# Gated mixture of shared and routed experts updating a diffusing field

A Trainium2 kernel in Tile, and a series of changes to it. Each change is traced through the code, then its result is given.

The kernel sorts 128 batches by expert into units of four slots and computes two shared experts, five items of sixteen slots and nine smaller groups. Matrix operands are split into a high and a low float32r part, and `unit` forms its products from seven plain or combined operands on the tensor engine. Expert outputs go through the DRAM tile `eo_d`, from which `load_gate` and `load_eo` gather each batch's rows; gate weights then mix them with the shared outputs and the `xn` rows before the diffusion step. Background work for the scalar, vector and GpSimd engines and the DMA queues is hung on numbered hooks inside each item. Matmuls and the DMAs issued through `dma` keep program order, and so do the `vec`, `act` and `gps` operations while `in_order` is on; Tile orders everything else from reads and writes and hands out the slots of each tag.

## The inputs

The reference program's inputs, by name, type and shape:

~~~text
x: float32 [128, 64, 256]
itok_B_0_2: int32 [128]
condB_zX: float32 [128]
condB_zY: float32 [128]
condB_zR: float32 [128]
L0_cond_wi: float32 [5, 256, 1024]
L0_cond_wo: float32 [5, 1024, 256]
L0_cond_swi: float32 [2, 256, 1024]
L0_cond_swo: float32 [2, 1024, 256]
L0_cond_g1: float32 [768, 256]
L0_cond_g2: float32 [256, 3]
~~~

## The kernel

This version passes the check below. Parts that the changes do not touch are left out, as marked.

~~~python
from contextlib import ExitStack
import concourse.bass as bass
import concourse.tile as tile
from concourse import mybir
from concourse._compat import with_exitstack
from concourse.masks import make_identity
F32 = mybir.dt.float32
F32R = mybir.dt.float32r
I32 = mybir.dt.int32
AF = mybir.ActivationFunctionType
ALU = mybir.AluOpType
AX = mybir.AxisListType
SP = mybir.EngineType.SP
P = 128
B, S, D, F = 128, 64, 256, 1024
NE = 5
NF = F // P
NQ = NF // 2
NB = 4
NU = B // NB + NE * (NB - 1) // NB
NSLOT = NU * NB
NQUAD = (B // NB - 3 * NE + 3) // 4
NPAIR = (B // NB - NE + 2) // 2
NBIG = NPAIR - 2 * NQUAD
NSURE = B // NB + 1 - 2 * NPAIR
HALF = NBIG - 1
UH = 2 * NPAIR + NSURE - 1
GROUPS = [(2 * NB * g, 2 * NB) for g in range(2 * NQUAD, NPAIR)] + [(u * NB, NB) for u in range(2 * NPAIR, UH)]
GROUPS.insert(HALF, (UH * NB, NB // 2))
NRUN = len(GROUPS)
GROUPS += [(u * NB, NB) for u in range(UH, NU)]
NG = len(GROUPS)
ST = 4
NT = S // ST
NP = NT // 2
N = ST * B
LAG = 2
EI = 100
NWARM = 8
# ... lines 40 to 42 left out
def cond_resid_kernel(ctx: ExitStack, tc: tile.TileContext, xg, xs, xn, itok, z, we, ws, g1, g2, out):
    nc = tc.nc
    const = ctx.enter_context(tc.tile_pool(name="const", bufs=1))
    wpool = ctx.enter_context(tc.tile_pool(name="wpool", bufs=8))
    win = ctx.enter_context(tc.tile_pool(name="win", bufs=2))
    pool4 = ctx.enter_context(tc.tile_pool(name="pool4", bufs=25))
    small = ctx.enter_context(tc.tile_pool(name="small", bufs=16))
    opool = ctx.enter_context(tc.tile_pool(name="opool", bufs=4))
    ppool = ctx.enter_context(tc.tile_pool(name="ppool", bufs=6, space=bass.MemoryType.PSUM))
    pseed = ctx.enter_context(tc.tile_pool(name="pseed", bufs=2, space=bass.MemoryType.PSUM))
    dram = ctx.enter_context(tc.tile_pool(name="dram", bufs=1, space=bass.MemoryType.DRAM))
    eo_d = dram.tile([NSLOT * NT, ST * D], F32, name="eo_d")
    sh_d = dram.tile([4, P, ST * D], F32, name="sh_d")
    wo_d = [dram.tile([P, 2 * 2 * D], F32, name=f"wo_d{i}") for i in range(2 * NQ)]
    wi_d = [dram.tile([P, 2, 7, P], F32, name=f"wi_d{i}") for i in range(2 * NQ)]
    def psum(name):
        return ppool.tile([P, 512], F32, tag="ps", name=name)
    def seeded(name):
        return pseed.tile([P, 512], F32, tag="pb", name=name)
    def slot4(name, dtype=F32R):
        return pool4.tile([P, 2, 512], dtype, tag="t4", name=name)
    def slot2(name, dtype=F32):
        return small.tile([P, 512], dtype, tag="s2", name=name)
    def mm(out_ap, lhsT, rhs, start, stop):
        tc.keep_in_program_order(
            nc.tensor.matmul(out_ap, lhsT=lhsT, rhs=rhs, start=start, stop=stop, skip_group_check=True)
        )
    class Ordered:
        on = False
        def __init__(self, engine):
            self.engine = engine
        def __getattr__(self, name):
            call = getattr(self.engine, name)
            def keep(*args, **kwargs):
                ins = call(*args, **kwargs)
                return tc.keep_in_program_order(ins) if Ordered.on else ins
            return keep
    vec, act, gps = (Ordered(engine) for engine in (nc.vector, nc.scalar, nc.gpsimd))
    def in_order(on):
        Ordered.on = on
    def dma(dst, src):
        tc.keep_in_program_order(nc.sync.dma_start(dst, src))
    def split(dst_hi, dst_lo, src, lo_eng):
        act.activation(dst_hi, src, AF.Copy)
        lo_eng.tensor_tensor(dst_lo, src, dst_hi.bitcast(F32), ALU.subtract)
    wsr, wop, wip = {}, {}, {}
    def load_ws(u, c0=0, c1=512):
        if u not in wsr:
            wsr[u] = slot4(f"wsr{u}", F32)
        e, q = divmod(u, NQ)
        dma(wsr[u][:, :, c0:c1], ws[e, :, 2 * q : 2 * q + 2, c0:c1])
    def slotw(name, shape, dtype):
        return wpool.tile(shape, dtype, tag="wo", name=name)
    def load_raw(u, src):
        wsr[u] = slotw(f"wsr{u}", [P, 2, 512], F32)
        dma(wsr[u], src)
    def split_wo(u):
        wop[u] = slotw(f"wo{u}", [P, 2, 2, D], F32R)
        split(wop[u][:, :, 0, :], wop[u][:, :, 1, :], wsr[u][:, :, 256:512], vec)
    def flat_wo(u):
        return wop[u].rearrange("p a b c -> p (a b c)").bitcast(F32)
    def keep_wo(u):
        dma(wo_d[u], flat_wo(u))
    def load_wo(u):
        wop[u] = slotw(f"wo{u}", [P, 2, 2, D], F32R)
        dma(flat_wo(u), wo_d[u])
# ... lines 109 to 118 left out
    def split_wi(u, parts=(0, 1)):
        r = wsr[u]
        if 0 in parts:
            wip[u] = win.tile([P, 2, 7, P], F32R, tag="w", name=f"wi{u}")
# ... lines 123 to 128 left out
    def keep_wi(u):
        dma(wi_d[u], wip[u].bitcast(F32))
    def load_wi(n, q):
        u = (n % 2) * NQ + q
        w = win.tile([P, 2, 7, P], F32R, tag="w", name=f"wi{n}_{q}")
        dma(w.bitcast(F32), wi_d[u])
        wip[n * NQ + q] = w
    xraw, xop, xsum = {}, {}, {}
    def load_x(p, order=((0, 0), (1, 0), (0, 1), (1, 1))):
        for k, l in order:
            xraw[p, k, l] = slot2(f"xr{p}_{k}{l}")
            dma(xraw[p, k, l], xs[2 * p + l, :, k, :])
    def by_batch(ap):
        return ap.rearrange("p (j s) -> p j s", s=S)
    def sum_x(p, i, eng):
        b11, b12, b21, b22 = (xraw[p, k, l] for k in range(2) for l in range(2))
        like = by_batch if p >= EI else (lambda ap: ap)
        x = xsum[p, i] = slot2(f"xt{p}_{i}")
        a, b = {
            T1: lambda: (b12, b11),
            T2: lambda: (b22, like(xsum[p, T1])),
            T3: lambda: (b22, b12),
            T4: lambda: (b21, like(xsum[p, T2])),
        }[i]()
        eng.tensor_tensor(like(x), a, b, ALU.subtract)
    def split_x(p, i, eng):
        src = {B11: (0, 0), B21: (1, 0), B22: (1, 1)}
        src = xraw[(p,) + src[i]] if i in src else xsum[p, i]
        x = xop[p, i] = slot4(f"x{p}_{i}")
        like = by_batch if p >= EI and i in (B11, B21, B22) else (lambda ap: ap)
        split(like(x[:, 0, :]), like(x[:, 1, :]), src, eng)
    def behind(first, dst, load):
        gps.tensor_copy(dst[..., 0:1], first[..., 0:1])
        load()
    def load_ws_behind(first, u, c0, c1):
        if u not in wsr:
            wsr[u] = slot4(f"wsr{u}", F32)
        behind(first, wsr[u][:, 0, c0:c1], lambda: load_ws(u, c0, c1))
# ... lines 167 to 179 left out
    idle = small.tile([P, 512], mybir.dt.bfloat16, tag="s2", name="idle")
# ... lines 181 to 185 left out
    it_i = const.tile([P, 1], I32, name="it_i")
    nc.gpsimd.dma_start(it_i, itok)
    zt = const.tile([P, 3], F32, name="zt")
    g1t = opool.tile([P, ST + 2, D], F32, tag="yb", name="g1t")
    g2t = const.tile([P, 2, 3], F32, name="g2t")
    ident = const.tile([P, P], F32, name="ident")
    tab = const.tile([1, NSLOT + NU + 1], I32, name="tab")
    gidx = const.tile([P, NT], I32, name="gidx")
    gone = const.tile([P, 1], I32, name="gone")
    def order_batches():
        make_identity(nc, ident)
        tri = const.tile([P, P], F32, name="tri")
# ... lines 198 to 201 left out
        ones = const.tile([P, P], F32, name="ones")
# ... lines 203 to 210 left out
        io_i = const.tile([P, NSLOT], I32, name="io_i")
        gps.iota(io_i, pattern=[[1, NSLOT]], base=0, channel_multiplier=0)
        io = const.tile([P, NSLOT], F32, name="io")
        vec.tensor_copy(io, io_i)
        bc_i = const.tile([P, 1], I32, name="bc_i")
        gps.iota(bc_i, pattern=[[0, 1]], base=0, channel_multiplier=1)
        bc = const.tile([P, 1], F32, name="bc")
        vec.tensor_copy(bc, bc_i)
        it = const.tile([P, 1], F32, name="it")
        vec.tensor_copy(it, it_i)
        vec.tensor_scalar(it, it, 0.0, float(NE - 1), ALU.max, ALU.min)
        oh = const.tile([P, NE], F32, name="oh")
# ... lines 223 to 227 left out
        rank = const.tile([P, NE], F32, name="rank")
        vec.tensor_copy(rank, pm[:, 0:NE])
        cnt = const.tile([P, NE], I32, name="cnt")
        vec.tensor_scalar(cnt, pm[:, NE : 2 * NE], float(NB - 1), None, ALU.add)
        cntb = const.tile([P, NE], I32, name="cntb")
        vec.tensor_scalar(cntb, cnt, -NB, None, ALU.bitwise_and)
        size = const.tile([P, 4, NE], F32, name="size")
        upto = const.tile([P, 4, NE], F32, name="upto")
# ... lines 236 to 248 left out
        base = const.tile([P, 4 * NE + 1], F32, name="base")
        vec.memset(base[:, 0:1], 0.0)
        vec.tensor_reduce(base[:, 1:], part, AX.X, ALU.add)
        shift = const.tile([P, 4, NE], F32, name="shift")
# ... lines 253 to 257 left out
        inside = const.tile([P, 3, NE], F32, name="inside")
# ... lines 259 to 263 left out
        slot = const.tile([P, 1], F32, name="slot")
        vec.tensor_reduce(slot, rank, AX.X, ALU.add)
        gf = const.tile([P, NT], F32, name="gf")
        slot16 = const.tile([P, 1], F32, name="slot16")
# ... lines 268 to 271 left out
        own = const.tile([P, NSLOT], F32, name="own")
# ... lines 273 to 276 left out
        ge = [const.tile([1, NU], F32, name=f"ge{i}") for i in range(4)]
        gt = const.tile([1, NU], F32, name="gt")
# ... lines 279 to 298 left out
    def clear_spare():
        zero = pool4.tile([P, ST * D], F32, tag="t4", name="zero")
        gps.memset(zero, 0.0)
        r0, r1 = UH * NB * NT, NSLOT * NT
        for r in range(r0, r1, P):
            n = min(P, r1 - r)
            dma(eo_d[r : r + n, :], zero[:n, :])
    graw, gw, gxr, gx, gval = {}, {}, {}, {}, {}
    spare = {}
    def own(g, key, make):
        if g < NRUN:
            return make()
        if key not in spare:
            spare[key] = make()
        return spare[key]
    def group_tile(g, shape, dtype, name):
        pool, tag = (pool4, "t4") if GROUPS[g][1] > NB else (small, "s2")
        return own(g, name, lambda: pool.tile(shape, dtype, tag=tag, name=f"{name}{g}"))
    def load_batches(s0, n, dst):
        for j0 in range(0, n, NB):
            _, vals = nc.values_load_multi_w_load_instructions(
                tab[0:1, s0 + j0 : s0 + j0 + NB], engines=(SP,), min_val=0, max_val=B - 1,
                skip_runtime_bounds_check_because="the table's entries are bounded on the chip",
            )
            for j in range(min(NB, n)):
                dma(dst(j0 + j), xg[bass.ds(vals[j], 1), :, :].rearrange("o p k -> p (o k)"))
    def load_group_x(g):
        s0, n = GROUPS[g]
        xr = gxr[g] = group_tile(g, [P, n, 2 * S], F32, "gxr")
        load_batches(s0, n, lambda j: xr[:, j, :])
    def expert_of(slot):
        u = slot // NB
        return nc.values_load(
            tab[0:1, NSLOT + u : NSLOT + u + 1], engines=(SP,), min_val=0, max_val=NE - 1,
            skip_runtime_bounds_check_because="the table's entries are bounded on the chip",
        )
    def group_expert(g):
        gval[g] = expert_of(GROUPS[g][0])
    def load_fours(n):
        s0 = (n - EI) * 4 * NB
        gval[n] = expert_of(s0)
        if n == EI:
            load_we(n, 0)
        xr = [opool.tile([P, ST + 2, D], F32, tag="yb", name=f"xr{n}_{l}") for l in range(2)]
        xr = [t.rearrange("p r d -> p (r d)")[:, 0 : 4 * S * NB].rearrange("p (j c) -> p j c", c=2 * S) for t in xr]
        load_batches(s0, 4 * NB, lambda j: xr[j // (2 * NB)][:, j % (2 * NB), :])
        for k in range(2):
            for l in range(2):
                xraw[n, k, l] = xr[l][:, :, k * S : (k + 1) * S]
    def load_we(n, q):
        load_raw(n * NQ + q, we[bass.ds(gval[n], 1), :, 2 * q : 2 * q + 2, :].rearrange("o p f c -> p (o f) c"))
    def load_group_w(g):
        group_expert(g)
        for h in range(NQ):
            r = own(g, ("raw", h), lambda: slot4(f"gwr{g}_{h}", F32))
            dma(r, we[bass.ds(gval[g], 1), :, 2 * h : 2 * h + 2, :].rearrange("o p f c -> p (o f) c"))
            graw[g, 2 * h], graw[g, 2 * h + 1] = r[:, 0, :], r[:, 1, :]
    def load_group(g):
        load_group_w(g)
        load_group_x(g)
    def load_first_group():
        load_group_x(0)
        group_expert(0)
        for f in range(NF):
            graw[0, f] = slot2(f"gwr0_{f}")
            dma(graw[0, f], we[bass.ds(gval[0], 1), :, f, :].rearrange("o p c -> p (o c)"))
    def split_group_x(g):
        hi = group_tile(g, [P, 2, GROUPS[g][1], S], F32R, "gxh")
        lo = group_tile(g, [P, 2, GROUPS[g][1], S], F32R, "gxl")
        src = gxr.pop(g).rearrange("p j (k s) -> p k j s", k=2)
        act.activation(hi, src, AF.Copy)
        gps.tensor_tensor(lo, src, hi.bitcast(F32), ALU.subtract)
        gx[g] = (hi.rearrange("p k j s -> p k (j s)"), lo.rearrange("p k j s -> p k (j s)"))
    def split_group_w(g, f):
        w = own(g, ("w", f), lambda: slot4(f"gw{g}_{f}"))
        split(w[:, 0, :], w[:, 1, :], graw[g, f], vec)
        gw[g, f] = w
    eot, yb, sh = {}, {}, {}
    wgt = const.tile([P, 3], F32, name="wgt")
    cz = const.tile([P, 3], F32, name="cz")
    gate_in = {}
    def gather(dst, src, idx):
        nc.gpsimd.indirect_dma_start(
            out=dst, out_offset=None, in_=src, in_offset=bass.IndirectOffsetOnAxis(ap=idx, axis=0)
        )
    def load_eo(t):
        eot[t] = pool4.tile([P, ST * D], F32, tag="t4", name=f"eo{t}")
        gather(eot[t], eo_d[:, :], gidx[:, t : t + 1])
    def load_y(t):
        yb[t] = opool.tile([P, ST + 2, D], F32, tag="yb", name=f"yb{t}")
        dma(yb[t][:, 2:, :], xn[:, t * ST : (t + 1) * ST, :])
    def load_gate():
        eog = small.tile([P, D], F32, tag="s2", name="eog")
        gather(eog, eo_d.rearrange("r (s d) -> (r s) d", d=D)[:, :], gone)
        gate_in["eo"] = eog
    def load_sh(t):
        for j in range(2):
            sh[t, j] = pool4.tile([P, ST, D], F32, tag="t4", name=f"sh{t}_{j}")
            dma(sh[t, j].rearrange("p s d -> p (s d)"), sh_d[2 * t + j])
    def load_row():
        row = gate_in["row"] = small.tile([P, 2, D], F32, tag="s2", name="row")
        for j in range(2):
            dma(row[:, j, :], sh_d[j, :, 0:D])
    def gate_shared():
        g = gate_in["s"] = small.tile([P, 4, P], F32, tag="s2", name="gis")
# ... lines 404 to 411 left out
    def gate_expert():
        g = gate_in["e"] = small.tile([P, 2, P], F32, tag="s2", name="gie")
# ... lines 414 to 419 left out
    def gate_hidden(src, blocks, name):
        ph = psum(name)
        for m in range(2):
            for i, block in enumerate(blocks):
                rhs = gate_in[src][:, i, :]
                mm(ph[:, m * P : (m + 1) * P], g1t[:, block, m * P : (m + 1) * P], rhs, i == 0, i == len(blocks) - 1)
        return ph[:, 0 : 2 * P]
    def gate_hidden_s():
        gate_in["hs"] = small.tile([P, 2 * P], F32, tag="s2", name="ghs")
        vec.tensor_copy(gate_in["hs"], gate_hidden("s", range(2, 6), "pgs"))
    def gate_hidden_e():
        gh = gate_in["h"] = small.tile([P, 2, P], F32, tag="s2", name="gh")
        flat = gh.rearrange("p m c -> p (m c)")
        vec.tensor_tensor(flat, gate_hidden("e", range(2), "pge"), gate_in["hs"], ALU.add)
        vec.tensor_scalar(flat, flat, 0.0, None, ALU.max)
    def gate_weights():
# ... lines 436 to 438 left out
        nmx = const.tile([P, 1], F32, name="nmx")
        lg = const.tile([P, 3], F32, name="lg")
# ... lines 441 to 444 left out
        sm = const.tile([P, 1], F32, name="sm")
# ... lines 446 to 448 left out
    def step_factors():
        vec.tensor_add(cz[:, 0:1], zt[:, 0:1], zt[:, 1:2])
        vec.tensor_scalar(cz[:, 0:1], cz[:, 0:1], -2.0, 1.0, ALU.mult, ALU.add)
        vec.tensor_add(cz[:, 0:1], cz[:, 0:1], zt[:, 2:3])
        vec.tensor_scalar(cz[:, 1:2], zt[:, 2:3], -1.0, None, ALU.mult)
        vec.tensor_scalar(cz[:, 2:3], zt[:, 1:2], 2.0, None, ALU.mult)
    def add_y(t, src, j, rows):
        y = yb[t][:, 2 + rows[0] : 2 + rows[-1] + 1, :]
        vec.scalar_tensor_tensor(y, src, wgt[:, j : j + 1], y, ALU.mult, ALU.add)
    def start_y(t, half):
        e = eot[t].rearrange("p (s d) -> p s d", d=D)
        add_y(t, e[:, 2 * half : 2 * half + 2, :], 0, (2 * half, 2 * half + 1))
    def halo(t):
        if t == 0:
            act.activation(yb[0][:, 1:2, :], yb[0][:, 3:4, :], AF.Copy)
        else:
            act.activation(yb[t][:, 0:2, :], yb[t - 1][:, ST : ST + 2, :], AF.Copy)
    dif = {}
    def half_rows(t, half):
        if t == 0:
            return (2, 2) if half == 0 else (4, 1)
        if t == NT - 1:
            return (1, 2) if half == 0 else (3, 1)
        return (1 + 2 * half, 2)
    def edges(dst, c, eng):
        if eng is act:
            act.activation(dst[..., 0 : D : D - 1], c[..., 1 : D - 1 : D - 3], AF.Copy, scale=2.0)
        else:
            eng.tensor_scalar(dst[..., 0 : D : D - 1], c[..., 1 : D - 1 : D - 3], 2.0, None, ALU.mult)
    def diffuse_a(t, half, eng=gps, edge=gps):
        y = yb[t]
        r0, n = half_rows(t, half)
        c = y[:, r0 : r0 + n, :]
        a, b, q = (small.tile([P, 2, D], F32, tag="s2", name=f"l{k}{t}_{r0}") for k in "abq")
        dif[t, half] = a[:, :n, :], b[:, :n, :], q[:, :n, :], c
        act.activation(q[:, :n, :], c, AF.Identity, bias=cz[:, 0:1], scale=cz[:, 1:2])
        eng.tensor_tensor(a[:, :n, 1 : D - 1], c[:, :, 0 : D - 2], c[:, :, 2:D], ALU.add)
        edges(a[:, :n, :], c, edge)
        eng.tensor_tensor(b[:, :n, :], y[:, r0 - 1 : r0 - 1 + n, :], y[:, r0 + 1 : r0 + 1 + n, :], ALU.add)
    def diffuse_b(t, half, step):
        a, b, q, c = dif[t, half]
        if step == 0:
            vec.tensor_mul(q, q, c)
        elif step == 1:
            vec.scalar_tensor_tensor(q, a, zt[:, 0:1], q, ALU.mult, ALU.add)
        else:
            vec.scalar_tensor_tensor(q, b, zt[:, 1:2], q, ALU.mult, ALU.add)
            diffuse_end(t, half)
    def diffuse_end(t, half):
        a, b, q, c = dif.pop((t, half))
        r0, n = half_rows(t, half)
        s0 = ST * t + r0 - 2
        dma(out[:, s0 : s0 + n, :], q)
    ha, hb, accs, late = {}, {}, {}, []
    def tokens(n):
        return n if n >= EI else n // 2
    def product(dst, w, i, x, start, stop):
        for j, (wp, xp) in enumerate(((0, 0), (0, 1), (1, 0))):
            mm(dst, w[:, wp, i, :], x[:, xp, :], start and j == 0, stop and j == 2)
    def hidden(store, key, src):
        h = slot4(f"h{key[0]}_{key[1]}{'ab'[store is hb]}")
        act.activation(h[:, 0, :], src, AF.Relu)
        vec.scalar_tensor_tensor(h[:, 1, :], src, 0.0, h[:, 0, :].bitcast(F32), ALU.max, ALU.subtract)
        store[key] = h
    def run(work):
        for w in work:
            w()
    def finish_late():
        run(late)
        late.clear()
    def unit(n, q, gaps, hooks):
# ... lines 520 to 522 left out
        pa = psum(f"pa{n}_{q}")
        pb = seeded(f"pb{n}_{q}")
        product(pa, w, A11, xop[p, B11], True, False)
        act.activation(pb, pa, AF.Copy)
        finish_late()
        run(gaps[0])
        run(hooks[0])
        product(pb, w, S2, xop[p, T2], False, False)
        product(pa, w, A12, xop[p, B21], False, True)
        u2 = slot2(f"u2_{n}_{q}")
        act.activation(u2, pb, AF.Copy)
        hidden(ha, (n, f), pa)
        run(gaps[1])
        run(hooks[1])
        product(pb, w, S3, xop[p, T3], False, False)
        pd = psum(f"pd{n}_{q}")
        product(pd, w, S1, xop[p, T1], True, False)
        u3 = slot2(f"u3_{n}_{q}")
        act.activation(u3, pb, AF.Copy)
        c22 = slot2(f"c22_{n}_{q}")
        vec.tensor_tensor(c22, pd, u3, ALU.add)
        run(gaps[2])
        run(hooks[2])
        product(pb, w, A22, xop[p, T4], False, True)
        product(pd, w, S4, xop[p, B22], False, True)
        hidden(hb, (n, f + 1), c22)
        soon = n < 2 or n >= EI
        for is_sum in (soon, not soon):
            if is_sum:
                vec.tensor_tensor(pd, pd, u2, ALU.add)
            else:
                hidden(ha, (n, f + 1), pb)
        late.append(lambda: hidden(hb, (n, f), pd))
        run(hooks[3])
    def plain_weights(u, raw):
        w = slot4(f"wi_plain{u}").rearrange("p h c -> p (h c)").rearrange("p (h f c) -> p h f c", h=2, f=2)
        split(w[:, 0, :, :], w[:, 1, :, :], raw[:, :, 0:256], vec)
        return w
    def plain_tile(n, q, l, w, x, bank, apart=False):
        ps = [bank(f"pu{n}_{q}{l}{f}") for f in range(2)]
        todo = [(k, j, wp, xp) for k in range(2) for j, (wp, xp) in enumerate(((0, 0), (0, 1), (1, 0)))]
        order = [(f, *t) for f in range(2) for t in todo] if apart else [(f, *t) for t in todo for f in range(2)]
        for f, k, j, wp, xp in order:
            mm(ps[f], w[:, wp, f, k * P : (k + 1) * P], x[k][:, xp, :], k + j == 0, k == 1 and j == 2)
        return [lambda f=f: hidden((ha, hb)[l], (n, 2 * q + f), ps[f]) for f in range(2)]
    def plain_units():
        x12 = slot4("x12")
        w = []
        def weights(u):
            w.append(plain_weights(u, wsr[u]))
        def tile(u, l, bank=psum):
            return plain_tile(0, u, l, w[u], (xop[0, B11], xop[0, B21]) if l == 0 else (x12, xop[0, B22]), bank)
        split_x(0, B11, vec)
        weights(0)
# ... lines 577 to 586 left out
        sum_wi(2, gps)
        wide, narrow = tile_a(0, 0)
        run(tile(1, 0))
        run(wide)
        split_wo(1)
        keep_wo(1)
# ... lines 593 to 599 left out
        split_x(0, T3, vec)
        run(narrow)
    def row_work(n, l, i, fs, wide):
        store = (ha, hb)[l]
        u0 = n * NQ if n >= EI else n % 2 * NQ
        def one(f):
            key = n, l, i
            if key not in accs:
                accs[key] = ppool.tile([P, 2, D], F32, tag="ps", name=f"acc{n}_{l}{i}")
            h, wo = store[n, f], wop[u0 + f // 2][:, f % 2, :, :]
            cols = slice(i * P, (i + 1) * P)
            if wide and n == 2 * NP - 1:
                for j in range(2):
                    mm(accs[key][:, 0, :], h[:, 0, cols], wo[:, j, :], f == 0 and j == 0, False)
            elif wide:
                mm(accs[key], h[:, 0, cols], wo, f == 0, False)
            else:
                mm(accs[key][:, 0, :], h[:, 1, cols], wo[:, 0, :], False, f == NF - 1)
                if f == NF - 1:
                    evacuate(n, l, i)
        return [lambda f=f: one(f) for f in fs]
    def tile_a(n, q):
        fs = (2 * q, 2 * q + 1)
        if n == 2 * NP - 1:
            return [[w for f in fs for i in range(ST) for w in row_work(n, 0, i, (f,), wide)] for wide in (True, False)]
        return [[w for i in range(ST) for w in row_work(n, 0, i, fs, wide)] for wide in (True, False)]
    def tile_b(n, rows, fs=range(NF)):
        return [[w for i in rows for w in row_work(n, 1, i, fs, wide)] for wide in (True, False)]
    def evacuate(n, l, i):
        acc = accs.pop((n, l, i))
        if n >= EI:
            o = small.tile([P, D], F32, tag="s2", name=f"eo{n}_{l}{i}")
            act.activation(o, acc[:, 0, :], AF.Copy)
            vec.tensor_add(o, acc[:, 1, :], o)
            r0 = ((n - EI) * 4 * NB + l * 2 * NB) * S + i * P
            dma(eo_d.rearrange("r (s d) -> (r s) d", d=D)[r0 : r0 + P, :], o)
        elif n < 2:
            if i == 0:
                sh[l, n] = pool4.tile([P, ST, D], F32, tag="t4", name=f"sh{l}_{n}")
# ... lines 639 to 641 left out
            if i == ST - 1:
                dma(sh_d[2 * l + n], sh.pop((l, n)).rearrange("p s d -> p (s d)"))
        else:
            t = n // 2 * 2 + l
            for half in (0,) if n == 2 * NP - 1 else (1, 0):
                add_y(t, acc[:, half, :], 1 + n % 2, (i, i))
    def item(n, before, bg):
        last, first = n == 2 * NP - 1, n == 0
        for q in range(NQ):
            hooks = [bg.get((q, j), []) for j in range(4)]
            if first and q < 2:
                gaps = None
            elif q == 0:
                gaps = before
            else:
                wide, narrow = tile_a(n, q - 1)
                gaps = [wide[:5], wide[5:], narrow]
            if first and q == 0:
                plain_units()
            elif last and q == NQ - 1:
                end_unit(n, gaps, hooks)
            elif not first or q > 1:
                unit(n, q, gaps, hooks)
        if last:
            return None
        wide, narrow = tile_a(n, NQ - 1)
        run(row_work(n, 1, 0, range(NF - 2), True))
        finish_late()
        run(wide)
        run(narrow)
        run(bg.get((NQ, 0), []))
        rest = row_work(n, 1, 0, (NF - 2, NF - 1), True)
        w1, _ = tile_b(n, (1,))
        run(rest + w1 + tile_b(n, (0, 1))[1])
        run(bg.get((NQ, 1), []))
        wide, narrow = tile_b(n, (2, 3))
        return [wide[: len(wide) // 2], wide[len(wide) // 2 :], narrow]
    last_raw, last_op = {}, {}
    def load_last(n):
        q, p = NQ - 1, n // 2
        last_raw["w"] = slot4("w_last", F32)
        dma(last_raw["w"][:, :, 0:256], ws[n % 2, :, 2 * q : 2 * q + 2, 0:256])
        last_raw["x"] = slot2("x_last")
        dma(last_raw["x"], xs[2 * p + 1, :, 0, :])
    def split_last_w(n):
        last_op["w"] = plain_weights("_last", last_raw["w"])
    def split_last_x(n):
        x = last_op["x"] = slot4("x12_last")
        split(x[:, 0, :], x[:, 1, :], last_raw["x"], vec)
    def diagonals():
        d = slot2("diag")
        last_op["d"] = [d[:, i * P : (i + 1) * P] for i in range(3)]
        for dst, f in zip(last_op["d"], (zt[:, 0:1], zt[:, 1:2], cz[:, 2:3])):
            act.activation(dst, ident, AF.Copy, scale=f)
    def end_unit(n, gaps, hooks):
# ... lines 697 to 700 left out
        run(out_a)
        for g in gaps:
            run(g)
        for h in hooks:
            run(h)
        for i in range(ST):
            for wide in (True, False):
                run(row_work(n, 0, i, (2 * q, 2 * q + 1), wide))
        diffuse_a(t - 1, 0, vec, act)
        out_b = plain_tile(n, q, 1, w, (last_op["x"], xop[p, B22]), psum, True)
# ... lines 711 to 713 left out
        for i in range(2):
            run(row_work(n, 1, i, range(NF - 2), True))
        diffuse_a(t - 1, 1, vec, act)
        halo(t)
        for step in range(3):
            diffuse_b(t - 1, 1, step)
        for i in range(2):
            run(row_work(n, 1, i, (NF - 2, NF - 1), True))
            run(row_work(n, 1, i, range(NF), False))
        diffuse_a(t, 0, vec, act)
        diffuse_b(t, 0, 0)
        run(row_work(n, 1, 2, range(NF), True))
        run(row_work(n, 1, 2, range(NF), False))
        diffuse_b(t, 0, 1)
        diffuse_b(t, 0, 2)
        b, c = y[:, ST, :], y[:, ST + 1, :]
        dx, dy, dyy = last_op["d"]
        qb, qc = (small.tile([P, D], F32, tag="s2", name=f"end_q{k}") for k in "bc")
        lb, lc = (psum(f"lin_{k}")[:, 0:D] for k in "bc")
        def beside(dst, row, stop=False):
            mm(dst[:, 1:D], dx, row[:, 0 : D - 1], False, False)
            mm(dst[:, 0 : D - 1], dx, row[:, 1:D], False, False)
            mm(dst[:, 0 : D : D - 1], dx, row[:, 1 : D - 1 : D - 3], False, stop)
        act.activation(qb, b, AF.Identity, bias=cz[:, 0:1], scale=cz[:, 1:2])
        diffuse_a(t, 1, vec, act)
        vec.tensor_mul(qb, qb, b)
        run(row_work(n, 1, 3, range(NF), True))
        run(row_work(n, 1, 3, range(NF), False))
        mm(lb, dy, y[:, ST - 1, :], True, False)
        mm(lc, dyy, b, True, False)
# ... lines 744 to 750 left out
        diffuse_b(t, 1, 2)
        vec.tensor_tensor(qc, lc, qc, ALU.add)
        nc.scalar.dma_start(out[:, S - 1, :], qc)
        vec.tensor_tensor(qb, lb, qb, ALU.add)
        nc.sync.dma_start(out[:, S - 2, :], qb)
    hbuf, gacc, total = {}, {}, []
    def up(g, f):
        w, (xh, xl), cols = gw[g, f], gx[g], GROUPS[g][1] * S
        ps = own(g, ("up", f % 2), lambda: (seeded if f % 2 and cols == 512 else psum)(f"up{g}_{f}"))
        todo = [(k, wp, xx) for k in range(2) for wp, xx in ((0, xh), (0, xl), (1, xh))]
        for i, (k, wp, xx) in enumerate(todo):
            mm(ps[:, :cols], w[:, wp, k * P : (k + 1) * P], xx[:, k, :], i == 0, i == len(todo) - 1)
        hi = own(g, ("h", f), lambda: slot2(f"gh{g}_{f}", F32R))
        lo = slot2(f"gl{g}_{f}", F32R) if cols == 512 else hi[:, 256:512]
        act.activation(hi[:, :cols], ps[:, :cols], AF.Relu)
        vec.scalar_tensor_tensor(
            lo[:, :cols], ps[:, :cols], 0.0, hi[:, :cols].bitcast(F32), ALU.max, ALU.subtract
        )
        hbuf[g, f] = hi, lo
    def down(g, fs):
        w = [gw.pop((g, f)) for f in fs]
        m = GROUPS[g][1] * S // P
        h = [hbuf.pop((g, f)) for f in fs]
        if fs[0] == 0:
            gacc[g] = [
                own(g, ("acc", i), lambda: ppool.tile([P, 2, D], F32, tag="ps", name=f"gacc{g}_{i}")) for i in range(m)
            ]
        def wide(i):
            for j, f in enumerate(fs):
                mm(gacc[g][i], h[j][0][:, i * P : (i + 1) * P], w[j][:, :, 256:512], f == 0, False)
        def narrow(i):
            for j, f in enumerate(fs):
                mm(gacc[g][i][:, 0, :], h[j][1][:, i * P : (i + 1) * P], w[j][:, 0, 256:512], False, f == NF - 1)
            if fs[-1] == NF - 1:
                store_group(g, i)
        work = [lambda i=i, part=part: part(i) for part in (wide, narrow) for i in range(m)]
        if (g, fs[-1]) == (NRUN - 1, NF - 1):
            return work
        run(work)
    def store_group(g, i):
        acc = gacc[g][i]
        o = own(g, ("o", i), lambda: small.tile([P, D], F32, tag="s2", name=f"ge{g}_{i}"))
        act.activation(o, acc[:, 0, :], AF.Copy)
        vec.tensor_add(o, acc[:, 1, :], o)
        r0 = GROUPS[g][0] * S + i * P
        dma(eo_d.rearrange("r (s d) -> (r s) d", d=D)[r0 : r0 + P, :], o)
    def ahead(g, f):
        if g >= NRUN:
            return
        if f == 0:
            if g == NRUN - 3:
                slots = nc.values_load(
                    tab[0:1, NSLOT + NU : NSLOT + NU + 1], min_val=0, max_val=NSLOT,
                    skip_runtime_bounds_check_because="the table's entries are bounded on the chip",
                )
                total.append(slots)
            if g + 1 < NRUN:
                if g <= NBIG and g != HALF:
                    load_group_w(g + 1)
                if g != HALF:
                    load_group_x(g + 1)
            if g < 2:
                reload(g)
            for u in range(3 * g, min(3 * g + 3, 2 * NQ)):
                load_wo(u)
            if g == NRUN - 2:
                load_x(1)
            if g == NRUN - 1:
                load_wi(2, 0)
                load_wi(2, 1)
                load_row()
        if f == 5 and g < 2:
            again(g)
        if g + 1 == HALF and f == 4:
            load_group_x(g + 2)
        if f == 6 and (g + 1 == HALF or NBIG <= g < NRUN - 2):
            load_group_w(g + 2)
        if g == 0 and f + FIRST < NF:
            split_group_w(0, f + FIRST)
        if g == HALF + 1 and f + 4 < NF:
            split_group_w(g, f + 4)
        if g + 1 < NRUN:
            if f == (0 if g == HALF else 4):
                split_group_x(g + 1)
            if g != HALF or f < 4:
                split_group_w(g + 1, f)
        elif f < 7:
            if f < 4:
                sum_x(1, T1 + f, gps)
            split_x(1, (B11, B21, T2, T3, T1, T4, B22)[f], vec)
    def stream(g0, g1):
        steps = [(g, tuple(range(f, f + LAG))) for g in range(g0, g1) for f in range(0, NF, LAG)]
        for i in range(len(steps) + 1):
            if i < len(steps):
                in_order(steps[i][0] == HALF)
                for f in steps[i][1]:
                    ahead(steps[i][0], f)
                    up(steps[i][0], f)
            if i >= 1:
                rest = down(*steps[i - 1])
        return rest
    def join(*parts):
        bg = {}
        for part in parts:
            for k, v in part.items():
                bg.setdefault(k, []).extend(v)
        return bg
    def at(k, *work):
        return {divmod(k, 4): list(work)}
    FIRST = 4
    def out_parts(u):
        split_wo(u)
        if u < 2 * NQ:
            keep_wo(u)
    def in_parts(u, parts):
        split_wi(u, parts)
        if 1 in parts and u < 2 * NQ:
            keep_wi(u)
    UNITS = list(range(2 * NQ)) + list(range(EI * NQ, (EI + NQUAD) * NQ))
    def load_unit(u):
        if u in wsr:
            return
        if u < 2 * NQ:
            load_ws(u)
        else:
            load_we(*divmod(u, NQ))
    def weights_of(n, first=0):
        parts = []
        for q in range(first, NQ):
            v = UNITS.index(n * NQ + q)
            own, *behind = UNITS[v : v + 4]
            if len(behind) > 0:
                parts.append(at(4 * q, lambda u=behind[0]: in_parts(u, (0,))))
                parts.append(at(4 * q + 1, lambda u=behind[0]: in_parts(u, (1,))))
            parts.append(at(4 * q + 2, lambda u=own: out_parts(u)))
            if len(behind) > 1:
                parts.append(at(4 * q + 3, lambda u=behind[1]: sum_wi(u, vec)))
            if len(behind) > 2:
                parts.append(at(4 * q + 3, lambda u=behind[2]: load_unit(u)))
        return join(*parts)
    def reload(u):
        e, q = divmod(u, NQ)
        load_raw(u, ws[e, :, 2 * q : 2 * q + 2, :])
    def again(u):
        sum_wi(u, gps)
        split_wi(u)
        keep_wi(u)
        wip.pop(u)
    ordering = order_batches()
    def order():
        next(ordering, None)
    bg = join(
        at(8, lambda: split_x(0, T1, vec), lambda: split_x(0, T4, vec), lambda: sum_wi(3, vec), lambda: load_ws(4)),
        weights_of(0, 2),
        at(14, order),
        at(16, order),
        at(17, order),
    )
    left = item(0, None, bg)
    def next_fours(n, sums, splits):
        return join(
            *(at(k, lambda i=i: sum_x(n, i, vec)) for i, k in zip((T1, T2, T3, T4), sums)),
            *(
                at(k, lambda i=i: split_x(n, i, gps if i == B22 else vec))
                for i, k in zip((B11, T2, B21, T3, T1, T4, B22), splits)
            ),
        )
    bg = join(
        weights_of(1),
        at(2, order),
        at(3, lambda: load_fours(EI)),
        at(8, lambda: dma(zt, z)),
        at(11, clear_spare, lambda: dma(g1t, g1), lambda: dma(g2t, g2)),
        next_fours(EI, (10, 12, 14, 16), (16, 16, 16, 16, 16, 17, 17)),
    )
    left = item(1, left, bg)
    for n in range(EI, EI + NQUAD):
        parts = [weights_of(n)]
        if n + 1 < EI + NQUAD:
            parts += [
                at(0, lambda: load_fours(n + 1)),
                next_fours(n + 1, (6, 10, 14, 16), (16, 16, 16, 16, 16, 17, 17)),
            ]
        else:
            parts += [
                at(12, load_first_group),
                at(16, lambda: split_group_x(0), *(lambda f=f: split_group_w(0, f) for f in range(FIRST))),
            ]
        left = item(n, left, join(*parts))
    for work in left:
        run(work)
    in_order(False)
    rest = stream(0, NRUN)
    tc.mark_branch_hint_location("seldom", "LikelyTaken", (mybir.EngineType.PE,))
    with tc.If(total[0] > UH * NB, label="seldom"):
        for g in range(NRUN, NG):
            load_group(g)
            split_group_x(g)
            for f in range(NF):
                split_group_w(g, f)
            stream(g, g + 1)
    in_order(True)
    def ahead_w(n):
        return {
            (q, 3): [lambda m=n + (q + 2) // NQ, r=(q + 2) % NQ: load_wi(m, r)]
            for q in range(NQ)
            if n * NQ + q + 2 < 2 * NP * NQ - 1
        }
    def next_x(p):
        if p == NP:
            return {}
        if p == 2:
            sums, splits, eng, slow = (8, 9, 10, 11), (12, 15, 14, 16, 16, 17, 16), gps, (B11, B21, B22)
        else:
            sums, splits, eng, slow = (10, 12, 14, 15), (15, 16, 16, 16, 16, 17, 17), vec, (B22,)
        return join(
            at(4, lambda: load_x(p)),
            *(at(k, lambda i=i: sum_x(p, i, eng)) for i, k in zip((T1, T2, T3, T4), sums)),
            *(
                at(k, lambda i=i: split_x(p, i, gps if i in slow else vec))
                for i, k in zip((B11, T2, B21, T3, T1, T4, B22), splits)
            ),
        )
    def diffusion(t, k, with_halo=True, second=3, steps=(0, 1, 2)):
        parts = [at(k, lambda: halo(t))] if with_halo else []
        for half in range(2):
            i = k + second * half
            parts.append(at(i, lambda half=half: diffuse_a(t, half)))
            for step in range(3):
                parts.append(at(i + 2 + steps[step] * half + step * (1 - half), lambda half=half, step=step: diffuse_b(t, half, step)))
        return join(*parts)
    def starts(t, k, apart=1):
        return join(*(at(k + apart * half, lambda half=half: start_y(t, half)) for half in range(2)))
    def sums(t, k):
        work = []
        for j in range(2):
            for half in range(2):
                rows = 2 * half, 2 * half + 1
                work.append(
                    lambda j=j, rows=rows: add_y(t, sh[t, j][:, rows[0] : rows[1] + 1, :], 1 + j, rows)
                )
        work += [lambda half=half: start_y(t, half) for half in range(2)]
        return join(*(at(k + i, w) for i, w in enumerate(work)))
    left = (rest, [], [])
    for p in range(1, NP):
        ta, tb = 2 * p, 2 * p + 1
        for e in range(2):
            n = 2 * p + e
            parts = [ahead_w(n)]
            if n == 2:
                parts.append(at(0, load_gate, gate_shared))
                parts.append(at(1, gate_hidden_s))
                parts.append(at(4, lambda: load_y(0)))
                parts.append(at(5, step_factors))
                parts.append(at(4, gate_expert))
                parts.append(at(6, gate_hidden_e, lambda: load_y(2)))
                parts.append(at(7, lambda: load_sh(0)))
                parts.append(at(8, lambda: load_eo(0)))
                parts.append(at(9, lambda: load_y(3)))
                parts.append(at(10, gate_weights))
# ... lines 1011 to 1031 left out
            elif e == 0:
# ... lines 1033 to 1036 left out
                parts.append(starts(tb, 13))
            else:
                parts.append(diffusion(ta - 1, 2))
                parts.append(next_x(p + 1))
            if n == 2 * NP - 1:
# ... lines 1042 to 1045 left out
                parts.append(at(12, lambda: halo(ta)))
            left = item(n, left, join(*parts))
def kernel(x, itok_B_0_2, condB_zX, condB_zY, condB_zR, L0_cond_wi, L0_cond_wo, L0_cond_swi, L0_cond_swo, L0_cond_g1, L0_cond_g2):
    import concourse.bacc as bacc
# ... lines 1050 to 1052 left out
    def weights(wi, wo):
        wi, wo = np.asarray(wi), np.asarray(wo)
        e = wi.shape[0]
        a = wi.reshape(e, 2, P, NF, P).transpose(0, 2, 3, 1, 4).reshape(e, P, NF, 2 * P)
        b = wo.reshape(e, NF, P, D).transpose(0, 2, 1, 3)
        return np.ascontiguousarray(np.concatenate([a, b], axis=-1))
    arrays = {
# ... lines 1060 to 1070 left out
    args = [
        nc.dram_tensor(f"{n}_in", a.shape, mybir.dt.from_np(a.dtype), kind="ExternalInput").ap()
        for n, a in arrays.items()
    ]
    args.append(nc.dram_tensor("y_out", (B, S, D), F32, kind="ExternalOutput").ap())
# ... lines 1076 to 1080 left out
~~~

## The check

Each version is built for the chip and then run in the instruction-level simulator with its race detector on. The run must end, and the outputs must be finite and agree with the reference within bounds. A version can fail by a data race (a PSUM bank conflict among them), a semaphore race, a deadlock, NaN or inf, wrong values, a read of memory that it has not written, or a refusal by the build. The simulator fills memory that was never written with NaN and refuses most reads of bytes that still belong to an earlier tile. Tile gives a tile its slot at its first write; tiles of one tag take their slots in the order in which the code first writes them, while other ready work may be reordered; a deadlock over slots is found when the kernel is built.

## Change 1, to the kernel above

~~~diff
--- before.py
+++ after.py
@@ -906,7 +906,7 @@
         at(16, order),
         at(17, order),
     )
-    left = item(0, None, bg)
+    left = item(0, ([], []), bg)
     def next_fours(n, sums, splits):
         return join(
             *(at(k, lambda i=i: sum_x(n, i, vec)) for i, k in zip((T1, T2, T3, T4), sums)),
@@ -921,7 +921,7 @@
         at(3, lambda: load_fours(EI)),
         at(8, lambda: dma(zt, z)),
         at(11, clear_spare, lambda: dma(g1t, g1), lambda: dma(g2t, g2)),
-        next_fours(EI, (10, 12, 14, 16), (16, 16, 16, 16, 16, 17, 17)),
+        next_fours(EI, (10, 12, 14, 15), (15, 16, 16, 16, 16, 17, 17)),
     )
     left = item(1, left, bg)
     for n in range(EI, EI + NQUAD):
~~~

The change passes item(0) a pair of empty lists in place of None, and moves the T4 sum_x and the B11 split_x of the first next_fours from hook 16 to hook 15. Two things are to be checked: whether item(0) runs correctly for any value of before, and whether the t4 slot that split_x(EI, B11) now takes earlier is released by work that need not wait behind it.

In `item`, q runs over 0 to 3 and the first test is `if first and q < 2:`, which sets `gaps = None`. For n == 0 it catches q = 0, so `gaps = before` is reached only by later items, and q = 2 and 3 build their gaps from `tile_a`. `before` is never read in item(0), so the pair of lists has no effect there.

Hook 15 is `divmod(15, 4)` = (3, 3), the last line of unit(1, 3). `sum_x(EI, T4)` there reads raw x loaded at hook 3 and `xsum[EI, T2]` written at hook 12.

In code order the live t4 tiles are then `ha[1, 6]`, `ha[1, 7]`, `hb[1, 0..5]` and `hb[1, 7]`, nine in all. The seven `xop[0, ...]` tiles have had their last product, `wsr[7]` was last read by `split_wo` at hook 14, and `zero` was stored at hook 11. B11 makes ten against `bufs=25`. Any slot it waits for is freed by instructions that stand before it in the code, so no circle closes.

Verdict: it passes the check.

Result: the version passed the check.

## Change 2, on top of change 1

~~~diff
--- before.py
+++ after.py
@@ -921,7 +921,7 @@
         at(3, lambda: load_fours(EI)),
         at(8, lambda: dma(zt, z)),
         at(11, clear_spare, lambda: dma(g1t, g1), lambda: dma(g2t, g2)),
-        next_fours(EI, (10, 12, 14, 15), (15, 16, 16, 16, 16, 17, 17)),
+        next_fours(EI, (10, 12, 14, 16), (16, 16, 16, 16, 16, 17, 17)),
     )
     left = item(1, left, bg)
     for n in range(EI, EI + NQUAD):
~~~

The change moves the T4 sum_x and the B11 split_x of the first next_fours from hook 15 to hook 16, and keeps the pair of empty lists passed to item(0). Two things are to be checked: whether xsum[EI, T4] and xop[EI, B11] are written before their first readers, and whether the t4 tiles first written at hooks 16 and 17 get slots without a circular wait.

Hook 16 is (4, 0), which `item` runs after `run(narrow)`; hook 17 is (4, 1). `sum_x(EI, T4)` reads raw x loaded at hook 3 and `xsum[EI, T2]` from hook 12, and `split_x(EI, T4)` reads its result at hook 17. `xop[EI, B11]` is first read by `product(pa, w, A11, xop[p, B11], True, False)` in unit(100, 0), in the next item. Both writers precede their readers.

At hook 16 every `ha[1, ...]` has had its last read, in `tile_a(1, 0)` to `tile_a(1, 3)`, the `xop[0, ...]` tiles ended with unit(1, 3), and `sh[0, 1]` was stored after row 3. Eight `hb[1, ...]` tiles remain, because rows 1 to 3 still need them. B11, T2, B21, T3 and T1 bring the t4 count to 13.

Before hook 17, `evacuate` opens `sh[1, 1]`; T4 and B22 then make 16 of 25. Since first writes in a tag follow code order, the earliest instruction not yet run always finds a slot that earlier code has released. No wait points forward.

Verdict: it passes the check.

Result: the version passed the check.

## Change 3, on top of change 2

~~~diff
--- before.py
+++ after.py
@@ -652,7 +652,8 @@
             if first and q < 2:
                 gaps = None
             elif q == 0:
-                gaps = before
+                wide, narrow = before
+                gaps = [wide[: len(wide) // 2], wide[len(wide) // 2 :], narrow]
             else:
                 wide, narrow = tile_a(n, q - 1)
                 gaps = [wide[:5], wide[5:], narrow]
@@ -674,8 +675,7 @@
         w1, _ = tile_b(n, (1,))
         run(rest + w1 + tile_b(n, (0, 1))[1])
         run(bg.get((NQ, 1), []))
-        wide, narrow = tile_b(n, (2, 3))
-        return [wide[: len(wide) // 2], wide[len(wide) // 2 :], narrow]
+        return tile_b(n, (2, 3))
     last_raw, last_op = {}, {}
     def load_last(n):
         q, p = NQ - 1, n // 2
@@ -937,8 +937,8 @@
                 at(16, lambda: split_group_x(0), *(lambda f=f: split_group_w(0, f) for f in range(FIRST))),
             ]
         left = item(n, left, join(*parts))
-    for work in left:
-        run(work)
+    wide, narrow = left
+    run(wide + narrow)
     in_order(False)
     rest = stream(0, NRUN)
     tc.mark_branch_hint_location("seldom", "LikelyTaken", (mybir.EngineType.PE,))
@@ -991,14 +991,15 @@
                 )
         work += [lambda half=half: start_y(t, half) for half in range(2)]
         return join(*(at(k + i, w) for i, w in enumerate(work)))
-    left = (rest, [], [])
+    left = rest, []
     for p in range(1, NP):
         ta, tb = 2 * p, 2 * p + 1
         for e in range(2):
             n = 2 * p + e
             parts = [ahead_w(n)]
             if n == 2:
-                parts.append(at(0, load_gate, gate_shared))
+                load_gate()
+                parts.append(at(0, gate_shared))
                 parts.append(at(1, gate_hidden_s))
                 parts.append(at(4, lambda: load_y(0)))
                 parts.append(at(5, step_factors))
~~~

The change makes item return and take a wide and narrow pair that it halves itself, passes rest as the wide part, and calls load_gate before item for n == 2. Two things are to be checked: whether the halves of rest keep the accumulation order in gacc[NRUN-1], and whether every eo_d row that load_gate may gather is written by a store_group issued before it.

`down(8, (6, 7))` returns `work` with m = 4 * 64 // 128 = 2, that is wide(0), wide(1), narrow(0), narrow(1). `left = rest, []` makes this the wide part, and item(2) cuts it into two and two. Both wides run in `gaps[0]`, both narrows in `gaps[1]`, each narrow followed by its `store_group`. The accumulation order in `gacc[8]` holds.

Group 8 covers slots 124 to 127, so `store_group` writes the 256-wide rows of `eo_d` from 124 * 64 = 7936 to 8191. No other line writes them: `clear_spare` begins at row `UH * NB * NT` = 2048, which is row 8192 in that view. Those two stores sit inside narrow, so they are traced only when unit(2, 0) runs `gaps[1]`.

`load_gate()` is now called while `parts` is being built, before `item(n, left, join(*parts))`. Tile sees the gather first and the stores after it; the stores wait for the gather, never the reverse. For batches placed in slots 124 to 127 the gather takes `eo_d` rows that nothing has filled, so they hold NaN in the simulator.

Verdict: it produces NaN or inf.

Result: the version produced NaN or inf.

~~~text
NonfiniteError: eo_d_81 has 768 nan elements, 2.34375% of the runs that the gather moves
~~~

## Change 4, to the kernel above

~~~diff
--- before.py
+++ after.py
@@ -783,10 +783,10 @@
                 mm(gacc[g][i][:, 0, :], h[j][1][:, i * P : (i + 1) * P], w[j][:, 0, 256:512], False, f == NF - 1)
             if fs[-1] == NF - 1:
                 store_group(g, i)
-        work = [lambda i=i, part=part: part(i) for part in (wide, narrow) for i in range(m)]
         if (g, fs[-1]) == (NRUN - 1, NF - 1):
-            return work
-        run(work)
+            return [lambda i=i: narrow(i) for i in range(m)]
+        for i in range(m):
+            narrow(i)
     def store_group(g, i):
         acc = gacc[g][i]
         o = own(g, ("o", i), lambda: small.tile([P, D], F32, tag="s2", name=f"ge{g}_{i}"))
~~~

The change removes the work list from down, returns the narrow(i) calls for the last step of group NRUN-1, and calls narrow(i) directly in the other steps. Two things are to be checked: whether each gacc[g][i] receives the products of wide(i), with the start at f == 0, before store_group reads it, and whether the returned list finishes group NRUN-1 before load_gate reads eo_d.

`down` still defines `wide`, but its only caller was the `work` list, which the diff deletes. The new lines call `narrow(i)` alone. The only matmuls into `gacc[g][i]` are then narrow's, which target `[:, 0, :]` with start False; the `f == 0` start was wide's.

Group 0 is the first to reach `down`. ppool has six slots, and six ps tiles are first written just before `gacc[0][0]`: the four row accumulators of item(104)'s second half and `up` for f = 0 and 2. So `gacc[0][0]` takes a used bank. Their matmuls covered all 512 columns and left the written bits set, and per the Trainium skill's PSUM page a matmul without the start flag adds where the bit is set. Narrow thus accumulates onto an earlier tile's sums, and `store_group` later reads `acc[:, 1, :]`, columns that no matmul of this tile writes. The bytes of `acc[:, 1, :]` still belong to the earlier tile when they are read; a chip would store wrong sums.

The returned narrows run in `gaps[0]` of unit(2, 0), ahead of `load_gate` in `hooks[0]`, so that order holds.

Verdict: it reads memory that it has not written, or goes out of bounds.

Result: the version read memory that it had not written, or went out of bounds.

~~~text
RuntimeError: Attempt to read data for psum tensor gacc0_0_3734 (id: 151) accessed memory that's potentially conflicting with
  - acc104_10_3485 (line 608, id: 143)
~~~
